# Reordered TensorE work and reassigned PSUM banks in the `between` phase of attention (key and query projections, forget-gate products, routing transposes)

A Trainium2 kernel in raw Bass, reviewed for correctness before it was run.

## The reference

~~~python
import numpy as np
import jax
import jax.numpy as jnp
def _softmax(x, axis=-1):
    return jax.nn.softmax(x, axis=axis)
def _gelu(x):
    return jax.nn.gelu(x, approximate=True)
def _silu(x):
    return jax.nn.silu(x)
def _sigmoid(x):
    return jax.nn.sigmoid(x)
def _layernorm(x, axis=-1, eps=1e-05):
    m = jnp.mean(x, axis=axis, keepdims=True)
    v = jnp.var(x, axis=axis, keepdims=True)
    return (x - m) / jnp.sqrt(v + eps)
def _scatter_add(tgt, idx, src, axis=0):
    return tgt.at[idx].add(src)
def _segment_sum(src, seg, n):
    return jax.ops.segment_sum(src, seg, n)
kernel_name = 'mk_macaron_d1_jaxref_r4_a06285'
def setup_inputs(seed: int=0):
    np.random.seed(seed)
    _w = jnp.asarray
    def _L0_attn_setup():
        import jax, jax.numpy as jnp
        import numpy as np
        B, N, D, H = (2, 512, 256, 8)
        HD = D // H
        EPS = 1e-06
        def _interleave(a, b):
            return jnp.stack([a, b], axis=2).reshape(a.shape[0], 2 * a.shape[1], a.shape[2], a.shape[3])
        def _l2norm(x):
            return x / jnp.sqrt(jnp.sum(x * x, axis=-1, keepdims=True) + EPS)
        def _dense_rnn(x, Wq, Wk, Wv, Wf1, Wf2, Wbeta, Wog1, Wog2, norm_w, Wo):
            b, n, d = x.shape
            q = jax.nn.silu(x @ Wq)
            k = jax.nn.silu(x @ Wk)
            v = jax.nn.silu(x @ Wv)
            f = x @ Wf1 @ Wf2
            log_f = jax.nn.log_sigmoid(f)
            beta = jax.nn.sigmoid(x @ Wbeta) * 2.0
            shp = (b, n, H, HD)
            q, k, v, log_f = (t.reshape(shp) for t in (q, k, v, log_f))
            k = _l2norm(k)
            k_ = -beta[..., None] * k
            zero = jnp.zeros(shp, x.dtype)
            gk = _interleave(log_f, zero)
            a = _interleave(k_ * jnp.exp(log_f), k_)
            bb = _interleave(k, k)
            kk = _interleave(zero, k)
            vv = _interleave(zero, v)
            qq = _interleave(zero, q)
            seq = tuple((jnp.moveaxis(t, 1, 0) for t in (gk, a, bb, kk, vv, qq)))
            S0 = jnp.zeros((b, H, HD, HD), x.dtype)
            def step(S, inp):
                g, a_t, b_t, k_t, v_t, q_t = inp
                bS = jnp.einsum('bhk,bhkv->bhv', b_t, S)
                S = jnp.exp(g)[..., None] * S + a_t[..., None] * bS[:, :, None, :] + k_t[..., None] * v_t[:, :, None, :]
                o = jnp.einsum('bhk,bhkv->bhv', q_t, S)
                return (S, o)
            _, o = jax.lax.scan(step, S0, seq)
            o = jnp.moveaxis(o, 0, 1)[:, 1::2]
            out = o.reshape(b, n, d)
            gate = x @ Wog1 @ Wog2
            y = out * jax.nn.sigmoid(gate)
            yh = y.reshape(b, n, H, HD)
            yh = yh / jnp.sqrt(jnp.mean(yh * yh, axis=-1, keepdims=True) + EPS)
            y = yh.reshape(b, n, d) * norm_w
            return y @ Wo
        key = jax.random.key(seed)
        ks = jax.random.split(key, 11)
        std = 0.02
        w = lambda k, shape: jax.random.normal(k, shape, dtype=jnp.float32) * std
        return {'x': jax.random.normal(ks[0], (B, N, D), dtype=jnp.float32), 'Wq': w(ks[1], (D, D)), 'Wk': w(ks[2], (D, D)), 'Wv': w(ks[3], (D, D)), 'Wf1': w(ks[4], (D, HD)), 'Wf2': w(ks[5], (HD, D)), 'Wbeta': w(ks[6], (D, H)), 'Wog1': w(ks[7], (D, HD)), 'Wog2': w(ks[8], (HD, D)), 'norm_w': jnp.ones((D,), dtype=jnp.float32), 'Wo': w(ks[9], (D, D))}
    _L0_attn_in = _L0_attn_setup()
    def _L0_ffn_setup():
        import jax, jax.numpy as jnp
        import numpy as np
        TOPK = 2
        key = jax.random.key(seed)
        k0, k1, k2, k3 = jax.random.split(key, 4)
        B, S, H, I, E = (4, 512, 256, 512, 8)
        return {'hidden_states': jax.random.normal(k0, (B, S, H), dtype=jnp.float32), 'w1': jax.random.normal(k1, (E, 2 * I, H), dtype=jnp.float32) * 0.02, 'w2': jax.random.normal(k2, (E, H, I), dtype=jnp.float32) * 0.02, 'router_w': jax.random.normal(k3, (E, H), dtype=jnp.float32) * 0.02}
    _L0_ffn_in = _L0_ffn_setup()
    _d = {'L0_attn_x': _L0_attn_in['x'], 'L0_attn_Wq': _L0_attn_in['Wq'], 'L0_attn_Wk': _L0_attn_in['Wk'], 'L0_attn_Wv': _L0_attn_in['Wv'], 'L0_attn_Wf1': _L0_attn_in['Wf1'], 'L0_attn_Wf2': _L0_attn_in['Wf2'], 'L0_attn_Wbeta': _L0_attn_in['Wbeta'], 'L0_attn_Wog1': _L0_attn_in['Wog1'], 'L0_attn_Wog2': _L0_attn_in['Wog2'], 'L0_attn_norm_w': _L0_attn_in['norm_w'], 'L0_attn_Wo': _L0_attn_in['Wo'], 'L0_ffn_w1': _L0_ffn_in['w1'], 'L0_ffn_w2': _L0_ffn_in['w2'], 'L0_ffn_router_w': _L0_ffn_in['router_w']}
    _x0 = _d['L0_attn_x']
    _d['L0_attn_x'] = jax.random.normal(jax.random.fold_in(jax.random.key(seed), 1), (4, 1024, 256), dtype=_x0.dtype)
    del _x0
    return _d
def reference(L0_attn_x, L0_attn_Wq, L0_attn_Wk, L0_attn_Wv, L0_attn_Wf1, L0_attn_Wf2, L0_attn_Wbeta, L0_attn_Wog1, L0_attn_Wog2, L0_attn_norm_w, L0_attn_Wo, L0_ffn_w1, L0_ffn_w2, L0_ffn_router_w):
    def _L0_attn_ref(x, Wq, Wk, Wv, Wf1, Wf2, Wbeta, Wog1, Wog2, norm_w, Wo):
        import jax, jax.numpy as jnp
        import numpy as np
        B, N, D, H = (2, 512, 256, 8)
        HD = D // H
        EPS = 1e-06
        def _interleave(a, b):
            return jnp.stack([a, b], axis=2).reshape(a.shape[0], 2 * a.shape[1], a.shape[2], a.shape[3])
        def _l2norm(x):
            return x / jnp.sqrt(jnp.sum(x * x, axis=-1, keepdims=True) + EPS)
        def _dense_rnn(x, Wq, Wk, Wv, Wf1, Wf2, Wbeta, Wog1, Wog2, norm_w, Wo):
            b, n, d = x.shape
            q = jax.nn.silu(x @ Wq)
            k = jax.nn.silu(x @ Wk)
            v = jax.nn.silu(x @ Wv)
            f = x @ Wf1 @ Wf2
            log_f = jax.nn.log_sigmoid(f)
            beta = jax.nn.sigmoid(x @ Wbeta) * 2.0
            shp = (b, n, H, HD)
            q, k, v, log_f = (t.reshape(shp) for t in (q, k, v, log_f))
            k = _l2norm(k)
            k_ = -beta[..., None] * k
            zero = jnp.zeros(shp, x.dtype)
            gk = _interleave(log_f, zero)
            a = _interleave(k_ * jnp.exp(log_f), k_)
            bb = _interleave(k, k)
            kk = _interleave(zero, k)
            vv = _interleave(zero, v)
            qq = _interleave(zero, q)
            seq = tuple((jnp.moveaxis(t, 1, 0) for t in (gk, a, bb, kk, vv, qq)))
            S0 = jnp.zeros((b, H, HD, HD), x.dtype)
            def step(S, inp):
                g, a_t, b_t, k_t, v_t, q_t = inp
                bS = jnp.einsum('bhk,bhkv->bhv', b_t, S)
                S = jnp.exp(g)[..., None] * S + a_t[..., None] * bS[:, :, None, :] + k_t[..., None] * v_t[:, :, None, :]
                o = jnp.einsum('bhk,bhkv->bhv', q_t, S)
                return (S, o)
            _, o = jax.lax.scan(step, S0, seq)
            o = jnp.moveaxis(o, 0, 1)[:, 1::2]
            out = o.reshape(b, n, d)
            gate = x @ Wog1 @ Wog2
            y = out * jax.nn.sigmoid(gate)
            yh = y.reshape(b, n, H, HD)
            yh = yh / jnp.sqrt(jnp.mean(yh * yh, axis=-1, keepdims=True) + EPS)
            y = yh.reshape(b, n, d) * norm_w
            return y @ Wo
        return _dense_rnn(x, Wq, Wk, Wv, Wf1, Wf2, Wbeta, Wog1, Wog2, norm_w, Wo)
    def _L0_ffn_ref(hidden_states, w1, w2, router_w):
        import jax, jax.numpy as jnp
        import numpy as np
        TOPK = 2
        orig_shape = hidden_states.shape
        H = orig_shape[-1]
        E = w1.shape[0]
        I = w2.shape[-1]
        dtype = hidden_states.dtype
        x = hidden_states.reshape(-1, H)
        gating = x @ router_w.T
        probs = jax.nn.softmax(gating.astype(jnp.float32), axis=-1)
        topk_weights, selected_experts = jax.lax.top_k(probs, TOPK)
        topk_weights = topk_weights.astype(dtype)
        out = jnp.zeros_like(x)
        for e in range(E):
            ew = jnp.sum(topk_weights * (selected_experts == e), axis=-1, keepdims=True)
            h = x @ w1[e].T
            gate = jax.nn.silu(h[:, :I])
            y = h[:, I:] * gate @ w2[e].T
            out = out + y * ew
        return out.reshape(orig_shape)
    x = L0_attn_x
    x = x + 0.5 * _L0_ffn_ref(_layernorm(x, axis=-1), L0_ffn_w1, L0_ffn_w2, L0_ffn_router_w)
    x = x + _L0_attn_ref(_layernorm(x, axis=-1), L0_attn_Wq, L0_attn_Wk, L0_attn_Wv, L0_attn_Wf1, L0_attn_Wf2, L0_attn_Wbeta, L0_attn_Wog1, L0_attn_Wog2, L0_attn_norm_w, L0_attn_Wo)
    x = x + 0.5 * _L0_ffn_ref(_layernorm(x, axis=-1), L0_ffn_w1, L0_ffn_w2, L0_ffn_router_w)
    return x
_drawn_inputs = setup_inputs
def setup_inputs(seed=0):
    import zlib
    import numpy as np
    out = dict(_drawn_inputs(seed))
    spreads = {'L0_attn_norm_w': (1.0, 0.2)}
    factors = {'L0_attn_Wf1': 8.0,
     'L0_attn_Wf2': 8.0,
     'L0_attn_Wbeta': 23.453,
     'L0_attn_Wog1': 8.0,
     'L0_attn_Wog2': 8.0,
     'L0_ffn_w1': 8.0,
     'L0_ffn_w2': 8.0,
     'L0_ffn_router_w': 8.0}
    for name, (base, spread) in spreads.items():
        noise = np.random.default_rng([zlib.crc32(name.encode()), seed]).standard_normal(out[name].shape)
        drawn = base * np.exp(spread * noise) if base else spread * noise
        out[name] = jnp.asarray(drawn.astype(out[name].dtype))
    for name, factor in factors.items():
        out[name] = (out[name] * factor).astype(out[name].dtype)
    return out
~~~

## The kernel before

This version passed the check below.

Parts that the change does not touch are left out, as marked.

~~~python
import math
import numpy as np
from contextlib import ExitStack
from dataclasses import dataclass
import concourse.bass as bass
from concourse import mybir
F32 = mybir.dt.float32
I32 = mybir.dt.int32
U32 = mybir.dt.uint32
ALU = mybir.AluOpType
ACT = mybir.ActivationFunctionType
AX = mybir.AxisListType
P = 128
BATCH, SEQ, DIM = 4, 1024, 256
TOKENS = BATCH * SEQ
KCH = DIM // P
EXPERTS, INNER, TOPK = 8, 512, 2
TILES = TOKENS // P
ICH = INNER // P
LN_EPS = 1e-5
SLOTS = TOKENS * TOPK // P + EXPERTS - 1
PAIRS = SLOTS // 2
assert SLOTS == 2 * PAIRS + 1
SPARE_TILES = EXPERTS - 1
AHEAD = 10
READY = 4
ROOM = TOKENS + P
XS_SPARE = EXPERTS * ROOM
XS_ROWS = XS_SPARE + SPARE_TILES * P
XW = DIM + 4
SUM_ROWS = TOKENS + P
GROUPS = 4
GT = TOKENS // P // GROUPS
LEAD, CHOSEN = 2, GROUPS - 1
HEADS, HD = 8, 32
HQ = P // HD
CHAINS = (HEADS // HQ) * BATCH
RANK = 32
EPS = 1e-6
CT = 16
SUB = 2 * CT
UN = 16
PT = CT * UN
PASSES = SEQ // PT
GS = CT + 1
LEVELS = (8, 4, 2, 1)
LW, RW = 16, 24
LOW, PAIR = 3, 2
FE = 12 * CT // 2
E_OFF = [0]
for _T in LEVELS[:LOW]:
    E_OFF.append(E_OFF[-1] + UN * (8 // _T) * (2 * _T + 1))
HS = 33 * SUB
FG = 2 * RANK + HEADS
# ... lines 55 to 92 left out
CONSTS = {"ident": P, "lower": P, "ones": P, "row": 64 + 2 * EXPERTS + TOKENS // P + SLOTS, "part": 1 + GT, "headsum": P, "headcol": HD}
SHARED = sum(w for n, w in CONSTS.items() if not n.startswith("head"))
# ... lines 95 to 117 left out
class Routing(Counting):
# ... lines 119 to 318 left out
    def count_tensor(self, pe, g):
# ... lines 320 to 323 left out
        flat = r.both[:, :, :].rearrange("p i e -> p (i e)")
        pe.matmul(r.p_c[g][0], r.lower[:, :], flat, start=True, stop=True).then_inc(r.s_cnt, 1)
        pe.matmul(r.p_c[g][1], r.ones[:, :], flat, start=True, stop=True).then_inc(r.s_cnt, 1)
def scatter(pool, rows, slot_u, xs, s_scat, tiles=range(GT)):
    for i in tiles:
# ... lines 329 to 408 left out
def ffn_first(nc, tag, x_in, x1, a, xs, pool_sems):
    with ExitStack() as ctx:
        sems = []
        def sb(name, shape, dt=F32):
            return ctx.enter_context(nc.sbuf_tensor(f"{tag}_{name}", shape, dt))
        def sem(name):
            sems.append(ctx.enter_context(nc.semaphore(f"{tag}_{name}")))
            return sems[-1]
        psum = [ctx.enter_context(nc.psum_tensor(f"{tag}_bank{i}", [P, 512], F32)) for i in range(8)]
# ... lines 418 to 495 left out
def ffn_second(nc, tag, a, table, x2, out, xs, pool_sems):
    with ExitStack() as ctx:
        sems = []
        def sb(name, shape, dt=F32):
            return ctx.enter_context(nc.sbuf_tensor(f"{tag}_{name}", shape, dt))
        def sem(name):
            sems.append(ctx.enter_context(nc.semaphore(f"{tag}_{name}")))
            return sems[-1]
        psum = [ctx.enter_context(nc.psum_tensor(f"{tag}_bank{i}", [P, 512], F32)) for i in range(8)]
# ... lines 505 to 592 left out
def experts(nc, sb, sem, psum, a, ident, table, wts, xs, total, pool_sems, first_of, late, rows_ahead, finish=None):
# ... lines 594 to 613 left out
    def early(m, first=0):
        return isinstance(m, int) and m < first + 2
    def tile(m, b):
        return rows_ahead[m] if early(m, ahead - 2) else rows[b][:, :]
# ... lines 618 to 622 left out
    def fetch(eng, copy, m, b, half):
# ... lines 624 to 626 left out
        copy(half_now[half][b][:, :, :], src.rearrange("p e k f -> p (e k) f")).then_inc(s_now[half], 1)
    with nc.Block(no_gpsimd_drain=True) as block:
        @block.sync
        def _(sp):
# ... lines 631 to 661 left out
        def _(pe):
            def turn_rows(m, j, b):
                arrived(pe, m, j, b)
                if not (isinstance(m, int) and m == 0):
                    pe.wait_ge(s_xTs, m)
                for k in range(KCH):
# ... lines 668 to 682 left out
            def down(m, b, e):
                pe.wait_ge(s_act, m + 1)
                if not (isinstance(m, int) and m == 0):
                    pe.wait_ge(s_ys, m)
                for k in range(ICH):
# ... lines 688 to 693 left out
            def step(j, b, last=False):
                m = 2 * j + b
                lead = isinstance(m, int) and m == 0
                if not last:
                    turn_rows(m + 1, j + (b == 1), 1 - b)
# ... lines 699 to 721 left out
            with pe.Fori(full // 2, PAIRS) as j:
                step(j, 0)
                step(j, 1)
            step(PAIRS, 0, last=True)
            down(SLOTS - 1, 0, expert(SLOTS - 1))
        @block.scalar
        def _(act):
            def route(m):
                if at.moments is not None and m == at.moments + 1:
                    act.preload_act_table_set("natural_log_exp_and_others")
                    r.std_scalar(act, g)
# ... lines 733 to 761 left out
            with act.Fori(full // 2 - 1, PAIRS) as j:
                for b in range(2):
                    step(2 * j + b, b)
            step(SLOTS - 1, 0, last=True)
            if finish is not None:
                for b in range(2):
# ... lines 768 to 770 left out
        def _(dve):
# ... lines 772 to 789 left out
            def step(m, j, b, last=False):
# ... lines 791 to 793 left out
                if not last:
                    fetch(dve, dve.tensor_copy, m + 1, 1 - b, 1)
                if not (isinstance(m, int) and m == 0):
                    weigh(m - 1, j if b == 1 else j - 1, 1 - b)
                if not last:
                    meta(m + 1, j + (b == 1), 1 - b)
            def route(m):
                if m == at.stats:
                    dve.wait_ge(late.s_x, 16 * BATCH)
                    dve.wait_ge(late.s_cst, late.constants)
                if at.stats is not None and at.stats <= m < at.stats + 2:
                    for i in range((m - at.stats) * GT // 2, (m - at.stats + 1) * GT // 2):
                        r.stats_vector(dve, late.x, i)
# ... lines 807 to 839 left out
            with dve.Fori((at.ranks + 5) // 2 + 1, PAIRS) as j:
                for b in range(2):
                    step(2 * j + b, j, b)
            step(SLOTS - 1, PAIRS, 0, last=True)
            weigh(SLOTS - 1, PAIRS, 0)
        @block.gpsimd
        def _(pool):
            def step(m, j, b):
                pool.wait_ge(s_ys, m + 1)
                if not (isinstance(m, int) and m == 0):
                    pool.wait_ge(s_out[1 - b], 16 * j if b == 0 else 16 * j + 16)
                pool.sem_inc(s_go, 1)
# ... lines 852 to 889 left out
def attn(nc, x1, x2, xs, w, f_scr, table, pool_sems):
    cst = w
    with ExitStack() as ctx:
        def last(name, shape, dt=F32):
            return ctx.enter_context(nc.sbuf_tensor(f"at_{name}", shape, dt))
        kept = []
        psum = [ctx.enter_context(nc.psum_tensor(f"at_bank{i}", [P, 512], F32)) for i in range(2)]
        wide = ctx.enter_context(nc.psum_tensor("at_wide", [P, 1024], F32))
        psum += [wide[:, 0:512], wide[:, 512:1024]]
        psum += [ctx.enter_context(nc.psum_tensor(f"at_bank{i}", [P, 512], F32)) for i in range(4, 8)]
        wq, wk, wv, wo = (last(n, [P, KCH, DIM]) for n in ("wq", "wk", "wv", "wo"))
        nw, rw = last("nw", [P, KCH]), last("rw", [P, KCH, EXPERTS])
        wcat = last("wcat", [P, KCH, FG])
        wrank = last("wrank", [P, DIM])
        consts, lasting = constants(last, sum(CONSTS.values()))
        ident, headsum, headcol = (lasting[n] for n in ("ident", "headsum", "headcol"))
# ... lines 906 to 913 left out
        lf = ek
        fg = last("fg", [FG, BATCH * PT])
        kept_rows, kept_slots = last("kept_rows", [P, GT, XW]), last("kept_slots", [P, TOPK, GT], U32)
        xT = gt[:, :, :].rearrange("p (k c) t -> p k (c t)", k=KCH)
        S = last("S", [P, CHAINS, HD])
        ta = last("ta", [P, UN, CHAINS, SUB + CT])
        for n in ("w", "const", "init", "stat", "in0", "in1"):
            kept.append(ctx.enter_context(nc.semaphore(f"at_{n}")))
        s_w, s_const, s_init, s_stat, *s_x = kept
        NT = BATCH * PT // P
# ... lines 924 to 937 left out
        def setup_scalar(act):
            act.dma_start(wrank[0:RANK, :], w["wf2"]).then_inc(s_w, 16)
            act.dma_start(wrank[RANK:2 * RANK, :], w["wog2"]).then_inc(s_w, 16)
            act.dma_start(wrank[2 * RANK:FG, :], cst["negsel"]).then_inc(s_w, 16)
            for h in range(2):
                act.wait_ge(s_x[h], 16 * BATCH // 2)
# ... lines 944 to 970 left out
        def emission(tag):
            scope, sems = ExitStack(), []
            def sb(name, shape, dt=F32, at=scope):
                return at.enter_context(nc.sbuf_tensor(f"{tag}_{name}", shape, dt))
            def sem(name):
                sems.append(scope.enter_context(nc.semaphore(f"{tag}_{name}")))
                return sems[-1]
            return scope, sb, sem, sems
        def routing(sb, sem, banks):
            return Routing(table, lasting, sb, sem, banks, rw, ident, [kept_rows], [kept_slots])
        for s in range(PASSES):
            scope, sb, sem, sems = emission(f"pass{s}" if s < PASSES - 1 else "end")
            with scope:
                early = ExitStack()
                first = {"ya": sb("ya", [P, NT, DIM], at=early), "wide4": [sb(f"wide4{i}", [P, 512], at=early) for i in range(4)]}
                early.close()
                a_top, tk = sb("a_top", [P, CHAINS * UN, RW]), sb("tk", [P, HQ, FE])
                fsum = [sb(f"fsum{i}", [P, UN // 4 * FE]) for i in range(2)]
                s_tk = sem("tk")
                with ExitStack() as buffers:
                    def tb(name, shape, dt=F32, at=None):
                        return sb(name, shape, dt, at=at if at is not None else buffers)
                    keyed = decays_and_triangles(tb, sem, psum, s, env, a_top, fsum, tk, s_tk)
                    between(nc, tb, sem, psum, s - 1 if s > 0 else None, s, env, first, routing, keyed, setup if s == 0 else None)
                fetched = {n: sem(n) for n in ("pre", "nxt")}
                invert_and_scan(nc, scope, sb, sem, psum, s, s + 1 if s < PASSES - 1 else None, env, fetched, a_sb, a_top, tk, s_tk, tm)
                clear(nc, sems)
        scope, sb, sem, sems = emission("last")
        with scope:
            first = {"ya": None, "wide4": [sb(f"wide4{i}", [P, 512]) for i in range(4)]}
            between(nc, sb, sem, psum, PASSES - 1, None, env, first, routing)
            clear(nc, sems)
        clear(nc, kept)
QUARTERS = [(g, c) for c in range(2) for g in range(2)]
def both(t, g, c):
    return t[:, g * BATCH + 2 * c:g * BATCH + 2 * c + 2, :].rearrange("p c t -> p (c t)")
def between(nc, sb, sem, psum, prev, nxt, env, z, routing, keyed=None, setup=None):
    (x2, xs, wq, wk, wo, wcat, wrank, ident, headsum, epsk, eps4, k, q, kb, gt, xT, fg, lf, table, pool_sems) = (
        env[n] for n in ("x2 xs wq wk wo wcat wrank ident headsum epsk eps4 k q kb gt xT fg lf table pool_sems").split())
    o, xr, xa, stats, ry = (env[n] for n in ("o", "xr", "xa", "stats", "roots"))
    ya, sqy = z["ya"], z["wide4"]
    lg = sqy
    ends, begins = prev is not None, nxt is not None
    routes = ends and begins
    NT = BATCH * PT // P
    JOBS = [(t, w, g, c) for t, w in ((k, wk), (q, wq)) for g, c in QUARTERS]
    JOB_BANKS = (0, 1, 2, 0, 1, 2, 3, 2)
    BANK_FREE = (0, 0, 0, 1, 2, 3, 0, 6)
    SQUARES = [psum[i] for i in (3, 2, 3, 2)]
    BETAS = [psum[i] for i in (7, 4, 5, 6)]
    def rows(t, n, b, first=0):
        return t[bass.ds(first + b * SEQ + n * PT, PT), :].rearrange("(i p) d -> p i d", p=P)
    with ExitStack() as scope:
        def tb(name, shape, dt=F32):
            return sb(name, shape, dt, at=scope)
        mean, var, rstd, dm = (tb(n, [P, NT]) for n in ("mean", "var", "rstd", "dm"))
        rn, sqk = ([tb(f"{n}{i}", [P, 512]) for i in range(4)] if begins else None for n in ("rn", "sqk"))
        xn = ya
        s_st = sem("st")
        s_var, s_std, s_xn, s_dve, s_tr, s_xt = (sem(n) for n in ("var", "std", "xn", "dve", "tr", "xt"))
        s_fg, s_fgc, s_bt, s_beta = sem("fg"), sem("fgc"), sem("bt"), sem("beta")
        s_mm, s_ev, s_lv, s_rv = sem("mm"), sem("ev"), sem("lv"), sem("rv")
        s_y, s_sqy, s_ssy, s_ly, s_ry, s_yn, s_wo, s_out = (sem("y" + n) for n in ("y", "sq", "ss", "l", "r", "n", "wo", "out"))
        s_f, s_a, s_e, s_l, s_lf, s_zero = (sem(n) for n in ("f", "a", "e", "l", "lf", "lz"))
        s_sq, s_ss, s_n1, s_n2, s_kn, s_bb, s_kb = (sem(n) for n in ("sq", "ss", "n1", "n2", "kn", "bb", "kb"))
        r = None
        if routes:
            small = [psum[3][:, i * P:i * P + GT * EXPERTS] for i in (0, 2, 3)]
            r = routing(lambda n, sh, dt=F32: sb("r_" + n, sh, dt, at=scope), sem, (psum[0:2], small[0:1], [(small[1], small[2])]))
        with nc.Block() as block:
            @block.sync
            def _(sp):
                stores = 0
                if setup is not None:
                    setup.sync(sp)
                if ends:
                    for b in range(BATCH):
                        sp.wait_ge(s_out, 2 * b + 2)
                        sp.dma_start(rows(x2, prev, b), xr[:, 2 * b:2 * b + 2, :]).then_inc(s_st, 16)
                        stores += 16
                if begins:
                    keyed.sync(sp)
                if stores:
                    sp.wait_ge(s_st, stores)
            @block.gpsimd
            def _(pool):
                if ends:
                    for j, (g, c) in enumerate(QUARTERS):
                        pool.wait_ge(s_y, j + 1)
                        pool.tensor_tensor(sqy[j][:, :], both(o, g, c), both(o, g, c), ALU.mult).then_inc(s_sqy, 1)
                if begins:
                    for j, (g, c) in enumerate(QUARTERS):
                        pool.wait_ge(s_ev, j + 1)
                        pool.tensor_tensor(sqk[j][:, :], both(k, g, c), both(k, g, c), ALU.mult).then_inc(s_sq, 1)
                    pool.wait_ge(s_ev, 8)
                    for n in range(CHAINS):
                        if n in keyed.first_of:
                            pool.wait_ge(s_kb, keyed.first_of[n] + 1)
                        keyed.gpsimd(pool, n)
            @block.tensor
            def _(pe):
                def job(j):
                    t, w, g, c = JOBS[j]
                    if BANK_FREE[j] > 0:
                        pe.wait_ge(s_ev, BANK_FREE[j])
                    if j == 6 and routes:
                        pe.wait_ge(r.s_rows, 1)
                    for kc in range(KCH):
                        i = pe.matmul(psum[JOB_BANKS[j]][:, :], w[:, kc, g * P:(g + 1) * P], xT[:, kc, c * 512:(c + 1) * 512],
                                      start=(kc == 0), stop=(kc == KCH - 1))
                    i.then_inc(s_mm, 1)
                if setup is not None:
                    pe.wait_ge(setup.s_const, 16)
                for first in (0, 2):
                    for j in range(first, first + 2) if ends else ():
                        pe.wait_ge(s_sqy, j + 1)
                        pe.matmul(psum[4 + j][:, :], headsum[:, :], sqy[j][:, :], start=True, stop=True).then_inc(s_ssy, 1)
                    for i in range(2 * first, 2 * first + 4) if begins else ():
                        pe.wait_ge(s_xn, i + 1)
                        if i >= 2:
                            pe.wait_ge(s_xt, i - 1)
                        for c in range(KCH):
                            t = pe.transpose(psum[i % 2][:, c * P:(c + 1) * P], xn[:, i, c * P:(c + 1) * P], ident[:, :])
                        t.then_inc(s_tr, 1)
                if begins:
                    if setup is not None:
                        pe.wait_ge(setup.s_w, setup.loads)
                    for c in range(2):
                        pe.wait_ge(s_xt, NT // 2 * (c + 1))
                        for kc in range(KCH):
                            t = pe.matmul(psum[2 + c][0:FG, :], wcat[:, kc, :], xT[:, kc, c * 512:(c + 1) * 512],
                                          start=(kc == 0), stop=(kc == KCH - 1))
                        t.then_inc(s_fg, 1)
                if ends:
                    for i in range(NT):
                        b, half = i // 2, i % 2
                        if i % (NT // 2) == 0:
                            pe.wait_ge(s_yn, 2 + 2 * (i // (NT // 2)))
                        if i >= 2:
                            pe.wait_ge(s_out, i - 1)
                        for g in range(2):
                            t = pe.matmul(psum[i % 2][:, 0:DIM], o[:, g * BATCH + b, half * P:(half + 1) * P], wo[:, g, :], start=(g == 0), stop=(g == 1))
                        t.then_inc(s_wo, 1)
                if begins:
                    pe.wait_ge(s_fgc, 2)
                    for j, (g, c) in enumerate(QUARTERS):
                        if ends:
                            pe.wait_ge(s_ly, j + 1)
                        pe.matmul(psum[4 + j][:, :], wrank[0:RANK, g * P:(g + 1) * P], fg[0:RANK, c * 512:(c + 1) * 512],
                                  start=True, stop=True).then_inc(s_f, 1)
                if routes:
                    r.gate_tensor(pe, 0)
                if begins:
                    for j in range(4):
                        job(j)
                if routes:
                    r.count_tensor(pe, 0)
                if begins:
                    for j in range(4, 8):
                        job(j)
                    pe.wait_ge(s_beta, 1)
                    pe.wait_ge(s_lf, 4)
                    for first in (0, 2):
                        for j in range(first, first + 2):
                            pe.wait_ge(s_sq, j + 1)
                            if first == 0:
                                pe.wait_ge(s_ev, 7 + j)
                            else:
                                pe.wait_ge(s_n1, j - 1)
                            pe.matmul(SQUARES[j][:, :], headsum[:, :], sqk[j][:, :], start=True, stop=True).then_inc(s_ss, 1)
                        for j in range(first, first + 2):
                            g, c = QUARTERS[j]
                            pe.matmul(BETAS[j][:, :], wrank[2 * RANK:FG, g * P:(g + 1) * P], fg[2 * RANK:FG, c * 512:(c + 1) * 512],
                                      start=True, stop=True).then_inc(s_bb, 1)
                    keyed.tensor(pe)
            @block.scalar
            def _(act):
                def job(j):
                    t, w, g, c = JOBS[j]
                    act.wait_ge(s_mm, j + 1)
                    act.activation(both(t, g, c), psum[JOB_BANKS[j]][:, :], ACT.Silu).then_inc(s_ev, 1)
                def turn(i):
                    act.wait_ge(s_tr, i + 1)
                    act.copy(xT[:, :, i * P:(i + 1) * P], psum[i % 2][:, 0:DIM].rearrange("p (k t) -> p k t", k=KCH)).then_inc(s_xt, 1)
                act.preload_act_table_set("natural_log_exp_and_others")
                if setup is not None:
                    setup.scalar(act)
                if begins:
                    act.wait_ge(s_var, 1)
                    act.activation(rstd[:, :], var[:, :], ACT.Ln).then_inc(s_lv, 1)
                    act.wait_ge(s_lv, 1)
                    act.activation(rstd[:, :], rstd[:, :], ACT.Exp, scale=-0.5).then_inc(s_std, 1)
                def spread(j):
                    act.wait_ge(s_ssy, j + 1)
                    act.activation(ry[j][:, :], psum[4 + j][:, :], ACT.Ln, bias=eps4[:, 0:1], scale=1.0 / HD).then_inc(s_ly, 1)
                def inverse_root(j):
                    act.wait_ge(s_ly, j + 1)
                    act.activation(ry[j][:, :], ry[j][:, :], ACT.Exp, scale=-0.5).then_inc(s_ry, 1)
                def decayed(j):
                    act.wait_ge(s_a, j + 1)
# ... lines 1171 to 1174 left out
                for first in (0, 2):
                    if ends and (first == 0 or not begins):
                        spread(first)
                        spread(first + 1)
                    if begins and ends:
                        act.wait_ge(s_y, first + 2)
                    for i in range(2 * first, 2 * first + 4) if begins else ():
                        turn(i)
                    if ends and first == 2 and begins:
                        spread(2)
                        spread(3)
                    if ends:
                        inverse_root(first)
                        inverse_root(first + 1)
                if begins:
                    for c in range(2):
                        act.wait_ge(s_fg, c + 1)
                        act.copy(fg[:, c * 512:(c + 1) * 512], psum[2 + c][0:FG, :]).then_inc(s_fgc, 1)
                    for j in range(4):
                        if routes and j == 2:
                            r.std_scalar(act, 0)
                        act.wait_ge(s_f, j + 1)
                        act.activation(lg[j][:, :], psum[4 + j][:, :], ACT.Abs).then_inc(s_a, 1)
                if routes:
                    r.turn_scalar(act, 0, spare=lambda i: decayed(i) if i < 4 else log1p(i - 4))
                    r.choose_scalar(act, 0)
                elif begins:
                    for j in range(4):
                        decayed(j)
                    for j in range(4):
                        log1p(j)
                if begins:
                    act.preload_act_table_set("silu_and_others")
                    for j in range(4):
                        job(j)
                    act.wait_ge(s_fgc, 2)
                    act.activation(fg[2 * RANK:FG, :], fg[2 * RANK:FG, :], ACT.Tanh, scale=0.5).then_inc(s_bt, 1)
                    for j in range(4, 8):
                        job(j)
                    act.preload_act_table_set("natural_log_exp_and_others")
                    keyed.open_scalar(act)
                    act.wait_ge(s_lf, 4)
                    for j in range(4):
# ... lines 1218 to 1221 left out
                        if j < 2:
                            keyed.factor(act, j)
                            keyed.sums(act, j)
                    if ends:
                        act.wait_ge(s_st, 16 * BATCH)
                    keyed.scalar(act)
            @block.vector
            def _(dve):
# ... lines 1230 to 1234 left out
                def log_f(j):
                    g, c = QUARTERS[j]
                    dve.wait_ge(s_l, j + 1)
                    dve.scalar_tensor_tensor(
# ... lines 1239 to 1241 left out
                if setup is not None:
                    setup.vector(dve)
                if begins:
                    dve.memset(lf[:, :, :].rearrange("p c (u s) -> p (c u) s", s=GS)[:, :, 0:1], 0.0).then_inc(s_zero, 1)
                    dve.tensor_tensor(mean[:, :], stats[:, :, 1], stats[:, :, 4], ALU.add)
# ... lines 1247 to 1253 left out
                for first in (0, 2):
                    if ends:
                        for g, c in QUARTERS[first:first + 2]:
                            dve.scalar_tensor_tensor(out=both(o, g, c), in0=both(gt, g, c), scalar=1.0, in1=both(o, g, c), op0=ALU.add, op1=ALU.mult).then_inc(s_y, 1)
                    if begins:
                        if first == 0:
                            dve.wait_ge(s_std, 1)
                            refine(dve, link, rstd, var, dm)
                        for i in range(2 * first, 2 * first + 4):
                            dve.tensor_scalar(xn[:, i, :], xa[:, i, :], mean[:, i:i + 1], rstd[:, i:i + 1],
                                              ALU.subtract, ALU.mult).then_inc(s_xn, 1)
                if ends:
                    for j, (g, c) in enumerate(QUARTERS):
                        dve.wait_ge(s_ry, j + 1)
                        dve.tensor_tensor(both(o, g, c), both(o, g, c), ry[j][:, :], ALU.mult).then_inc(s_yn, 1)
                    for i in range(NT + 1):
                        if i < NT:
                            dve.wait_ge(s_wo, i + 1)
                            dve.tensor_tensor(xr[:, i, :], xr[:, i, :], psum[i % 2][:, 0:DIM], ALU.add).then_inc(s_out, 1)
                        if i > 0 and routes:
                            dve.wait_ge(s_out, i)
                            r.stats_vector(dve, xr, i - 1)
                if routes:
# ... lines 1277 to 1280 left out
                    r.logits_vector(dve, 0)
                    r.choose_vector(dve, 0, lambda: log_f(3))
                elif begins:
                    if setup is not None:
                        setup.vector_end(dve)
                    for j in range(4):
                        log_f(j)
                if begins:
                    dve.wait_ge(s_bt, 1)
                    dve.tensor_scalar(fg[2 * RANK:FG, :], fg[2 * RANK:FG, :], 1.0, None, ALU.add).then_inc(s_beta, 1)
                    dve.wait_ge(s_zero, 1)
                    dve.wait_ge(s_lf, 4)
                    dve.wait_ge(s_ev, 5)
                    keyed.decay(dve, 0)
                    keyed.decay(dve, 1)
                    for j, (g, c) in enumerate(QUARTERS):
                        dve.wait_ge(s_n2, j + 1)
                        dve.tensor_tensor(both(k, g, c), both(k, g, c), rn[j][:, :], ALU.mult).then_inc(s_kn, 1)
# ... lines 1299 to 1321 left out
def decays_and_triangles(tb, sem, psum, s, env, a_top, fsum, tk, s_tk):
    (k, kf, kfk, q, kb, qb, lf, eg, ek, mask, headcol, f_scr, a_sb, tm) = (
        env[n] for n in "k kf kfk q kb qb lf eg ek mask headcol f_scr a_sb tm".split())
    HALVES = CHAINS // 2
# ... lines 1326 to 1328 left out
    def quarter(n):
        return QUARTERS.index((n % 2, n // 2 // 2))
    def regroup(sp, n):
        c = chain(n)
# ... lines 1333 to 1352 left out
    HG = UN // 2 * GS
    gx = [psum[i][:, 0:UN * GS].rearrange("p (u s) -> p u s", s=GS) for i in range(2)]
    pmask = [psum[i][:, UN * GS:UN * GS + HG] for i in range(2)]
    E = env["wide"]
    A, A_top, p_f = psum[4:6], psum[6], psum[7]
    s_pm, s_gx, s_gs, s_d, s_f = sem("pm"), sem("gx"), sem("gs"), sem("sub"), sem("fd")
    s_E, s_eg, s_low, s_key = sem("E"), sem("eg"), sem("low"), sem("key")
    s_kf, s_lt, s_pr = sem("kf"), sem("late"), sem("pr")
    s_A, s_At, s_ts, s_go = sem("A"), sem("At"), sem("ts"), sem("ago")
    s_Ae, s_Ate, s_tse = sem("Ae"), sem("Ate"), sem("tse")
    def level(t, l):
        T = LEVELS[l]
# ... lines 1365 to 1367 left out
    def pairs(l, half):
        T = LEVELS[l]
        e = E[:, E_OFF[l] + half * T:E_OFF[l] + half * T + 1]
        return bass.AP(tensor=e.tensor, offset=e.offset, ap=[list(e.ap[0]), [(2 * T + 1) * (8 // T), UN], [2 * T + 1, 8 // T], [1, T], [1, 2]])
    def after(l):
        T = LEVELS[l]
# ... lines 1374 to 1392 left out
    def differences(dve, n):
        b, c = n % 2, chain(n)
        dve.wait_ge(s_gs, n + 1)
        if n >= 2:
            dve.wait_ge(s_E, n - 1)
        for l, T in enumerate(LEVELS[:LOW]):
            dve.tensor_tensor(level(d[b], l).rearrange("p (u m) x -> p u m x", u=UN),
                              around(gx[b], T, 0, 1), around(gs[b][:, :, :], T, T, 0), ALU.subtract)
        dve.wait_ge(s_f, n + 1)
        dve.tensor_tensor(ek[:, c, :].rearrange("p (u s) -> p u s", s=GS),
                          gs[b][:, :, CT:GS].to_broadcast([P, UN, GS]), gx[b], ALU.subtract).then_inc(s_d, 1)
    def keys(dve, n):
# ... lines 1405 to 1408 left out
        for l in (1, 2, 0):
            T = LEVELS[l]
            nb = 8 // T
            if l == 0 and n >= 2:
                dve.wait_ge(s_At, 2 * (n // 2))
            lo, hi = sides(n, l)
# ... lines 1415 to 1432 left out
    def gpsimd(pool, n):
# ... lines 1434 to 1441 left out
        NB = PT // 2
        def planes(inner):
            return bass.AP(tensor=kfk, offset=0, ap=[[(1 + CHAINS) * PT, P], [2, NB]] + inner + [[(1 + c) * PT, 2]])
        pool.wait_ge(s_f, n + 1)
        pool.tensor_tensor(kf, k[:, c, :], fd[b][:, :], ALU.mult).then_inc(s_kf, 1)
        pool.tensor_tensor(late[:, :, :], qb[:, :, c, :].rearrange("p a (n r) -> p a n r", r=2)[:, :, :, 1],
# ... lines 1448 to 1461 left out
    def factor(act, n):
# ... lines 1463 to 1465 left out
        act.activation(fd[b][:, :].rearrange("p (u t) -> p u t", t=CT),
                       lf[:, c, :].rearrange("p (u s) -> p u s", s=GS)[:, :, 1:GS], ACT.Exp).then_inc(s_f, 1)
    def sums(act, n):
        b, c = n % 2, chain(n)
# ... lines 1470 to 1477 left out
    def exps(act, n):
# ... lines 1479 to 1482 left out
        for l in (1, 2, 0):
            T = LEVELS[l]
# ... lines 1485 to 1524 left out
    def tensor(pe):
        def tiles(bank, u0, lo, hi):
            for uu in range(UN // 2):
                for h in range(HQ):
                    r = slice(HD * h, HD * h + HD)
                    t = pe.matmul(bank[r, uu * 2 * RW:(uu + 1) * 2 * RW],
                                  lo[r, u0 + uu, :, :].rearrange("p l c -> p (l c)"),
                                  hi[r, u0 + uu, :, :].rearrange("p l c -> p (l c)"), start=True, stop=True)
            return t
        def one(j, b):
# ... lines 1535 to 1537 left out
            for x in range(4):
                t = pe.matmul(p_f[x * HD:(x + 1) * HD, 0:UN // 4 * FE], headcol[:, :],
                              prod[b][:, x * UN // 4 * FE:(x + 1) * UN // 4 * FE], start=True, stop=True)
            t.then_inc(s_ts, 1)
            pe.wait_ge(s_low, n + 1)
# ... lines 1543 to 1570 left out
def invert_and_scan(nc, scope, sb, sem, psum, s, nxt, env, z, a_sb, a_top, tk, s_tk, tm):
    ident, ta, mask, xT, fg, wv, wrank, v, gt = (env[n] for n in "ident ta mask xT fg wv wrank v gt".split())
    def tb(name, shape):
        return sb(name, shape, at=scope)
    ng = tb("ng", [P, HQ * HS])
    aq = tb("aq", [P, CT, HQ, SUB])
# ... lines 1577 to 1582 left out
    VALUES = [(t, g, c) for t in (v, gt) for g, c in QUARTERS]
    KEYS, GROUPS = 4 * LOW, 6 * LOW
    SIZES = (2, 4, 8, 16)
    SMALL = sum(2 * (2 * m - 1) for m in SIZES[:-1])
    TERMS = ((0, 1, 3, 5, 7, 9, 11, 15, 13), (0, 1, 2, 3, 5, 7, 9, 11, 15, 13))
    FORMED = ((1, 5, 8, 11, 14, 17, 20, 22, 23), (1, 2, 3, 7, 10, 13, 16, 19, 21, 22))
    REUSED = ({7: 1, 8: 2, 10: 3, 12: 4, 14: 5}, {7: 1, 8: 2, 9: 3, 10: 4, 12: 5, 14: 6})
    PARTS = len(TERMS[0])
# ... lines 1591 to 1609 left out
    def runs(n):
        level, gq = place(n)
        T = LEVELS[level]
# ... lines 1613 to 1625 left out
    def inverse(eng):
        n = [0]
        def step(ins):
            n[0] += 1
            ins.then_inc(s_inv, 1)
            if n[0] > 1:
                eng.wait_ge(s_inv, n[0] - 1)
        for size, m in enumerate(SIZES[:-1]):
            if size == 0:
                eng.wait_ge(s_fine, 1)
# ... lines 1636 to 1701 left out
    with nc.Block() as block:
# ... lines 1703 to 1717 left out
        def _(pe):
# ... lines 1719 to 1735 left out
            def total(p, y):
# ... lines 1737 to 1743 left out
                else:
                    H = CT // 2
# ... lines 1746 to 1759 left out
            def gate(j):
                t, g, c = VALUES[j]
                pe.wait_ge(s_vale, j - 3)
                pe.matmul(psum[j][:, :], wrank[RANK:2 * RANK, g * P:(g + 1) * P], fg[RANK:2 * RANK, c * 512:(c + 1) * 512],
                          start=True, stop=True).then_inc(s_val, 1)
            for n in range(KEYS):
                forth(n)
# ... lines 1767 to 1884 left out
def scan(sem, psum, s, env, z, nxt, home0, home1, home2, home3):
    k, q, kb, v, eg, ek, ta, S, ident = (env[n] for n in "k q kb v eg ek ta S ident".split())
    o, xa, stats, s_pre, s_nxt = env["o"], env["xa"], env["stats"], z["pre"], z["nxt"]
    NT = BATCH * PT // P
    HC = CHAINS // 2
    KQ = SUB + CT
    RO = KQ + SUB
# ... lines 1892 to 1897 left out
    ROWS = [(CHAINS, KQ), (CHAINS, SUB), (CHAINS, CT * 2)]
    HALF = (HC, SUB)
# ... lines 1900 to 1914 left out
    STAT = 6
# ... lines 1916 to 1946 left out
    def tensor(pe):
        def step(u, b):
# ... lines 1949 to 1953 left out
            for f in range(2):
# ... lines 1955 to 1960 left out
                tiles(lambda c, r: pe.matmul(b_p[f][r, c, 0:KQ], S[r, ch + c, :], kq[b][r, ch + c, :],
                                             start=(c == 0), stop=False, skip_group_check=True)).then_inc(s_r[f], 1)
            for f in range(2):
                ch = HC * f
# ... lines 1965 to 1968 left out
                tiles(lambda c, r: pe.matmul(b_u[f][r, c * HD:(c + 1) * HD], tu[b][r, ch + c, :], R[f][r, c, :],
                                             start=True, stop=True)).then_inc(s_u[f], 1)
            for f in range(2):
                ch = HC * f
# ... lines 1973 to 1976 left out
                tiles(lambda c, r: pe.matmul(b_p[f][r, c, SUB:RO], U[f][r, c, :], ar[b][r, ch + c, :],
                                             start=False, stop=(c == HC - 1), skip_group_check=True)).then_inc(s_d[f], 1)
            spin(128)
        def spin(columns):
# ... lines 1981 to 2061 left out
def pool_dma_semaphores(nc, ctx, tag):
    return {n: ctx.enter_context(nc.semaphore(f"{tag}_{n}")) for n in ("scat", "late", "out0", "out1")}
def macaron(nc, a, x, out):
    def scratch(name, shape):
        return nc.dram_tensor(name, shape, F32, kind="Internal").ap()
    with ExitStack() as ctx:
# ... lines 2068 to 2071 left out
        def sb(name, shape, dt=F32):
            return ctx.enter_context(nc.sbuf_tensor(f"table_{name}", shape, dt))
        table = Table(sb, lambda n: ctx.enter_context(nc.semaphore(f"table_{n}")), CHOSEN)
# ... lines 2075 to 2090 left out
def kernel(**inputs):
# ... lines 2092 to 2095 left out
    for name, a in layouts({k: np.asarray(v) for k, v in inputs.items()}).items():
        a = np.ascontiguousarray(a)
        arrays[f"in_{name}_dram"] = a
        aps[name] = nc.dram_tensor(f"in_{name}_dram", a.shape, mybir.dt.from_np(a.dtype), kind="ExternalInput").ap()
    out = nc.dram_tensor("out_0_dram", (TOKENS, DIM), F32, kind="ExternalOutput").ap()
# ... lines 2101 to 2104 left out
~~~

## The change

The change fills TensorE idle time in `between`. Each forget-gate product is issued right after a pair of Wo tiles, and the first two key projections run before the routing gate instead of after it. To free a bank for those projections, the routing transposes are packed into the two halves of bank 0. `JOB_BANKS` and `BANK_FREE` are renumbered so that jobs 0 and 1 use banks 1 and 2.

~~~diff
--- before.py
+++ after.py
@@ -1013,10 +1013,10 @@
     ends, begins = prev is not None, nxt is not None
     routes = ends and begins
     NT = BATCH * PT // P
     JOBS = [(t, w, g, c) for t, w in ((k, wk), (q, wq)) for g, c in QUARTERS]
-    JOB_BANKS = (0, 1, 2, 0, 1, 2, 3, 2)
-    BANK_FREE = (0, 0, 0, 1, 2, 3, 0, 6)
+    JOB_BANKS = (1, 2, 0, 1, 0, 2, 3, 2)
+    BANK_FREE = (0, 0, 0, 1, 3, 2, 0, 6)
     SQUARES = [psum[i] for i in (3, 2, 3, 2)]
     BETAS = [psum[i] for i in (7, 4, 5, 6)]
     def rows(t, n, b, first=0):
         return t[bass.ds(first + b * SEQ + n * PT, PT), :].rearrange("(i p) d -> p i d", p=P)
@@ -1035,9 +1035,9 @@
         s_sq, s_ss, s_n1, s_n2, s_kn, s_bb, s_kb = (sem(n) for n in ("sq", "ss", "n1", "n2", "kn", "bb", "kb"))
         r = None
         if routes:
             small = [psum[3][:, i * P:i * P + GT * EXPERTS] for i in (0, 2, 3)]
-            r = routing(lambda n, sh, dt=F32: sb("r_" + n, sh, dt, at=scope), sem, (psum[0:2], small[0:1], [(small[1], small[2])]))
+            r = routing(lambda n, sh, dt=F32: sb("r_" + n, sh, dt, at=scope), sem, ([psum[0][:, i * DIM:(i + 1) * DIM] for i in range(2)], small[0:1], [(small[1], small[2])]))
         with nc.Block() as block:
             @block.sync
             def _(sp):
                 stores = 0
@@ -1078,8 +1078,15 @@
                     for kc in range(KCH):
                         i = pe.matmul(psum[JOB_BANKS[j]][:, :], w[:, kc, g * P:(g + 1) * P], xT[:, kc, c * 512:(c + 1) * 512],
                                       start=(kc == 0), stop=(kc == KCH - 1))
                     i.then_inc(s_mm, 1)
+                def forget(j):
+                    g, c = QUARTERS[j]
+                    pe.wait_ge(s_fgc, 2)
+                    if ends:
+                        pe.wait_ge(s_ly, j + 1)
+                    pe.matmul(psum[4 + j][:, :], wrank[0:RANK, g * P:(g + 1) * P], fg[0:RANK, c * 512:(c + 1) * 512],
+                              start=True, stop=True).then_inc(s_f, 1)
                 if setup is not None:
                     pe.wait_ge(setup.s_const, 16)
                 for first in (0, 2):
                     for j in range(first, first + 2) if ends else ():
@@ -1110,20 +1117,21 @@
                             pe.wait_ge(s_out, i - 1)
                         for g in range(2):
                             t = pe.matmul(psum[i % 2][:, 0:DIM], o[:, g * BATCH + b, half * P:(half + 1) * P], wo[:, g, :], start=(g == 0), stop=(g == 1))
                         t.then_inc(s_wo, 1)
+                        if begins and i % 2 == 1:
+                            forget(i // 2)
+                if begins and not ends:
+                    for j in range(4):
+                        forget(j)
                 if begins:
-                    pe.wait_ge(s_fgc, 2)
-                    for j, (g, c) in enumerate(QUARTERS):
-                        if ends:
-                            pe.wait_ge(s_ly, j + 1)
-                        pe.matmul(psum[4 + j][:, :], wrank[0:RANK, g * P:(g + 1) * P], fg[0:RANK, c * 512:(c + 1) * 512],
-                                  start=True, stop=True).then_inc(s_f, 1)
+                    job(0)
+                    job(1)
                 if routes:
                     r.gate_tensor(pe, 0)
                 if begins:
-                    for j in range(4):
-                        job(j)
+                    job(2)
+                    job(3)
                 if routes:
                     r.count_tensor(pe, 0)
                 if begins:
                     for j in range(4, 8):
~~~

## The check

The check is the build for the chip, then a run in the instruction-level simulator with its race detector on. The run must end, and the outputs must be finite and agree with the reference within bounds. The ways it can end:

A. it passes
B. a data race: two accesses to the same memory (SBUF, PSUM or DRAM) that nothing orders, a PSUM bank conflict among them
C. a semaphore race: a wait that different increments can meet, or an increment or clear that is not ordered with a wait and can change what the wait sees
D. deadlock or hang: instructions wait on each other for ever, whether the build finds the cycle, the simulator stops, or the run times out
E. NaN or inf turns up in an output or on the way
F. wrong values: finite, but they differ from the reference by more than the check allows
G. a read of memory that was never written or still holds another tile's data, or an access out of bounds
H. the build refuses the kernel: no space, an operand or instruction that the hardware rules do not allow, or a check of the builder such as low-precision accumulation
I. the chip stops the program with an error

## The review, before the run

The riskiest case is a middle pass, where `ends`, `begins` and `routes` all hold. TensorE order is now: headsum products and transposes, fg products, eight Wo tiles with `forget(0..3)` after the odd ones, `job(0)`, `job(1)`, `gate_tensor`, `job(2)`, `job(3)`, `count_tensor`, jobs 4 to 7.

**Bank 1, Wo tile 7 against `job(0)`.** This place deserves the least trust.
- Wo tile i writes `psum[i % 2][:, 0:DIM]`, so tile 7 is in bank 1. VectorE reads it in `dve.tensor_tensor(xr[:, i, :], xr[:, i, :], psum[i % 2][:, 0:DIM], ALU.add).then_inc(s_out, 1)`, which brings `s_out` to 8.
- `JOB_BANKS[0]` is now 1 and `BANK_FREE[0]` is 0, so `job(0)` waits for nothing and overwrites all 512 columns of bank 1.
- The last TensorE waits before it are `pe.wait_ge(s_out, i - 1)` at i = 7, which is `s_out >= 6`, then `s_fgc >= 2` and `s_ly >= 4` in `forget(3)`.
- `s_out >= 6` covers the reads of tiles 0 to 5. `s_ly` and `s_fgc` come from ScalarE work that does not depend on VectorE's tile 7 add.
- Nothing therefore orders the read of tile 7 before the write of `job(0)`. Only the duration of `forget(3)` separates them.
- Previously `gate_tensor` stood between. Its input needs statistics of every `xr` tile, so it came after all eight `s_out` increments. Moving `job(0)` ahead removed that implicit order.

**Bank 0, routing transposes.** The two buffers were `psum[0:2]`, two banks. They are now two halves of `psum[0]`. If `gate_tensor` fills one buffer while ScalarE's `turn_scalar` drains the other, as two buffers suggest, then a TensorE write and a ScalarE read meet in one bank and the same partitions. The Trainium skill's PSUM page says such accesses collide even at disjoint columns. The waits are in lines left out, so this is a second suspicion of the same kind.

**Checked and found safe**
- Bank 2 for `job(1)`: fg chunk 0 is drained before `s_fgc` reaches 2, and `forget` waits for that.
- Bank 0 for `job(2)`: the last gate product needs the last transposed tile, so the bank is drained by then. The old `job(0)` relied on the same thing.
- Later bank reuse: job 3 in bank 1 waits `s_ev >= 1` (job 0). Job 4 in bank 0 waits 3 (job 2). Job 5 in bank 2 waits 2 (job 1). Job 7 in bank 2 waits 6 (job 5). All are right.
- Job 6 in bank 3 keeps its `r.s_rows` wait. `SQUARES` in banks 3 and 2 still wait `s_ev` 7 and 8.
- `dve.wait_ge(s_ev, 5)` before `keyed.decay` still covers banks 0 and 1, whose last jobs are now 4 and 3.
- `forget(j)` writes bank 4 + j after `s_ly >= j + 1`, so the headsum result has been read. `s_f` still gets four increments, in order.
- Deadlock: `forget(0)` waits for `s_fgc` after Wo tile 1. ScalarE reaches the fg copies without any Wo result, so there is no cycle. `job(3)` waited on `s_ev >= 1` before `count_tensor` in the old code too.
- First pass (`begins` only): all transposes are drained by `s_xt >= 8`, so bank 1 is free for `job(0)`. Last pass (`ends` only): no job and no `forget` runs.
- Shapes: `psum[0][:, i * DIM:(i + 1) * DIM]` is 256 columns, enough for two 128-column transposes. Arithmetic is unchanged.

If the overwrite came early in time, `xr` tile 7 would receive projection values and the output would be wrong. The race detector should object to the unordered pair first.

A 5%, B 89%, C 1%, D 1%, E 0.5%, F 2%, G 0.5%, H 0.5%, I 0.5%.

Forecast: B.

## The result

The version failed with a data race.

~~~text
PsumBankConflict: PSUM bank conflict (core 0): DVE READ(at_bank1) and the earlier PE WRITE(at_bank1) both use PSUM bank 1, partitions 0-31, and nothing orders them: the earlier instruction is PE instruction #4310 and engine DVE is only synchronized with PE instructions through #4307. Two engines may not access one 2048-byte PSUM bank within the same 32-partition quadrant at the same time, reads included and whether or not their bytes overlap (here partitions 0-127 on PE and 0-127 on DVE): the bank is one single-ported RAM per partition and the hardware does not arbitrate. On trn2 the NEFF runs to completion and NRT reports TRAINIUM_NC_ERROR_TYPE_PSUM_COLLISION (NRT_EXEC_COMPLETED_WITH_ERR, code 1004), a colliding read can return corrupted data and a colliding Activation or DVE write is mostly dropped; measured for every pairing of a PE write, an Activation read or write and a DVE read or write in one block, clean across quadrants and across banks. Order the two with a semaphore wait, or put them on different banks. (neuron-cc's scheduler fences such pairs, in a pass concourse does not run; Tile serializes the accesses to each PSUM bank.)
Prior Instruction I-7088 :  PE Matmult out=[dt.float32@at_bank1_set:[[512, 128], [1, 512]]] in=[dt.float32@at_gt_set+1024:[[2048, 128], [1, 512]], dt.float32@at_wk_set+256:[[512, 128], [1, 128]]] start_tensor_calc=False stop_tensor_calc=True tile_size=(128, 128) tile_position=(0, 0)  update:S[pass1_mm]++1
Current Instruction I-7830 : DVE TensorTensor wait:S[pass1_ywo]>=8 out=[dt.float32@at_a_sb_set+3840:[[6144, 128], [1, 256]]] in=[dt.float32@at_a_sb_set+3840:[[6144, 128], [1, 256]], dt.float32@at_bank1_set:[[512, 128], [1, 256]]] op=AluOpType.add  update:S[pass1_yout]++1
~~~

## The repair

A later version passed the same check. Against the failing version:

~~~diff
--- before.py
+++ after.py
@@ -1008,20 +1008,20 @@
     (x2, xs, wq, wk, wo, wcat, wrank, ident, headsum, epsk, eps4, k, q, kb, gt, xT, fg, lf, table, pool_sems) = (
         env[n] for n in ("x2 xs wq wk wo wcat wrank ident headsum epsk eps4 k q kb gt xT fg lf table pool_sems").split())
     o, xr, xa, stats, ry = (env[n] for n in ("o", "xr", "xa", "stats", "roots"))
     ya, sqy = z["ya"], z["wide4"]
     lg = sqy
     ends, begins = prev is not None, nxt is not None
     routes = ends and begins
     NT = BATCH * PT // P
     JOBS = [(t, w, g, c) for t, w in ((k, wk), (q, wq)) for g, c in QUARTERS]
-    JOB_BANKS = (1, 2, 0, 1, 0, 2, 3, 2)
-    BANK_FREE = (0, 0, 0, 1, 3, 2, 0, 6)
+    JOB_BANKS = (2, 0, 1, 2, 0, 2, 3, 2)
+    BANK_FREE = (0, 0, 0, 1, 2, 4, 0, 6)
     SQUARES = [psum[i] for i in (3, 2, 3, 2)]
     BETAS = [psum[i] for i in (7, 4, 5, 6)]
     def rows(t, n, b, first=0):
         return t[bass.ds(first + b * SEQ + n * PT, PT), :].rearrange("(i p) d -> p i d", p=P)
     with ExitStack() as scope:
         def tb(name, shape, dt=F32):
             return sb(name, shape, dt, at=scope)
         mean, var, rstd, dm = (tb(n, [P, NT]) for n in ("mean", "var", "rstd", "dm"))
         rn, sqk = ([tb(f"{n}{i}", [P, 512]) for i in range(4)] if begins else None for n in ("rn", "sqk"))
@@ -1030,19 +1030,19 @@
         s_var, s_std, s_xn, s_dve, s_tr, s_xt = (sem(n) for n in ("var", "std", "xn", "dve", "tr", "xt"))
         s_fg, s_fgc, s_bt, s_beta = sem("fg"), sem("fgc"), sem("bt"), sem("beta")
         s_mm, s_ev, s_lv, s_rv = sem("mm"), sem("ev"), sem("lv"), sem("rv")
         s_y, s_sqy, s_ssy, s_ly, s_ry, s_yn, s_wo, s_out = (sem("y" + n) for n in ("y", "sq", "ss", "l", "r", "n", "wo", "out"))
         s_f, s_a, s_e, s_l, s_lf, s_zero = (sem(n) for n in ("f", "a", "e", "l", "lf", "lz"))
         s_sq, s_ss, s_n1, s_n2, s_kn, s_bb, s_kb = (sem(n) for n in ("sq", "ss", "n1", "n2", "kn", "bb", "kb"))
         r = None
         if routes:
             small = [psum[3][:, i * P:i * P + GT * EXPERTS] for i in (0, 2, 3)]
-            r = routing(lambda n, sh, dt=F32: sb("r_" + n, sh, dt, at=scope), sem, ([psum[0][:, i * DIM:(i + 1) * DIM] for i in range(2)], small[0:1], [(small[1], small[2])]))
+            r = routing(lambda n, sh, dt=F32: sb("r_" + n, sh, dt, at=scope), sem, (psum[0:2], small[0:1], [(small[1], small[2])]))
         with nc.Block() as block:
             @block.sync
             def _(sp):
                 stores = 0
                 if setup is not None:
                     setup.sync(sp)
                 if ends:
                     for b in range(BATCH):
                         sp.wait_ge(s_out, 2 * b + 2)
@@ -1119,22 +1119,22 @@
                             t = pe.matmul(psum[i % 2][:, 0:DIM], o[:, g * BATCH + b, half * P:(half + 1) * P], wo[:, g, :], start=(g == 0), stop=(g == 1))
                         t.then_inc(s_wo, 1)
                         if begins and i % 2 == 1:
                             forget(i // 2)
                 if begins and not ends:
                     for j in range(4):
                         forget(j)
                 if begins:
                     job(0)
-                    job(1)
                 if routes:
                     r.gate_tensor(pe, 0)
                 if begins:
+                    job(1)
                     job(2)
                     job(3)
                 if routes:
                     r.count_tensor(pe, 0)
                 if begins:
                     for j in range(4, 8):
                         job(j)
                     pe.wait_ge(s_beta, 1)
                     pe.wait_ge(s_lf, 4)
~~~

## Which parts matter

Each of these was run through the same check:

- only the part of the repair at lines 1128 to 1128 (from `job(1)`) of the failing version: read memory that it had not written, or went out of bounds ("RuntimeError: Attempt to read data for psum tensor at_wide (id: 11) accessed memory that's potentially conflicting with /   - ffn1_bank2 (line 417, ")
- only the part of the repair at lines 1132 to 1132 (from `job(2)`) of the failing version: failed with a data race ("PsumBankConflict: PSUM bank conflict (core 0): Activation READ(at_wide) and the earlier PE WRITE(at_wide) both use PSUM bank 2, partitions 0-31, and nothing orders them: the earlier instruction is PE instruction #1728 and engine Activation is only synchronized with PE instructions through #1726. Two engines may not access one 2048-byte PSUM bank within the same 32-partition quadrant at the same time, reads included and whether or not their bytes overlap (here partitions 0-127 on PE and 0-127 on Activation): the bank is one single-ported RAM per partition")
- the repair without its part at lines 1039 to 1039 (from `r = routing(lambda n, sh, dt=F32: sb("r_" + n, sh, dt, at=scope), sem,`) of the failing version: failed with a data race ("PsumBankConflict: PSUM bank conflict (core 0): Activation READ(at_bank0) and the earlier PE WRITE(at_bank0) both use PSUM bank 0, partitions 0-31, and nothing orders them: the earlier instruction is PE instruction #4314 and engine Activation is only synchronized with PE instructions through #4312. Two engines may not access one 2048-byte PSUM bank within the same 32-partition quadrant at the same time, reads included and whether or not their bytes overlap (here partitions 0-127 on PE and 0-127 on Activation): the bank is one single-ported RAM per partiti")
- the repair without its part at lines 1128 to 1128 (from `job(1)`) of the failing version: failed with a data race ("PsumBankConflict: PSUM bank conflict (core 0): Activation READ(at_bank0) and the earlier PE WRITE(at_bank0) both use PSUM bank 0, partitions 0-31, and nothing orders them: the earlier instruction is PE instruction #1728 and engine Activation is only synchronized with PE instructions through #1726. Two engines may not access one 2048-byte PSUM bank within the same 32-partition quadrant at the same time, reads included and whether or not their bytes overlap (here partitions 0-127 on PE and 0-127 on Activation): the bank is one single-ported RAM per partiti")
- the repair without its part at lines 1132 to 1132 (from `job(2)`) of the failing version: read memory that it had not written, or went out of bounds ("RuntimeError: Attempt to read data for psum tensor at_bank0 (id: 9) accessed memory that's partially uninitialized")
- only the part of the repair at lines 1017 to 1018 (from `JOB_BANKS = (1, 2, 0, 1, 0, 2, 3, 2)`) of the failing version: failed with a data race, as before

## Why

**The fault.** In a middle pass, Wo tile i goes to `psum[i % 2][:, 0:DIM]`. With `NT` = 4 · 256 / 128 = 8, the last tile, i = 7, lies in bank 1. VectorE drains it in `dve.tensor_tensor(xr[:, i, :], xr[:, i, :], psum[i % 2][:, 0:DIM], ALU.add).then_inc(s_out, 1)`.

The change places `job(0)` after the Wo loop and `forget(3)`, sends it to bank 1 with `JOB_BANKS = (1, 2, 0, 1, 0, 2, 3, 2)`, and gives it no wait because `BANK_FREE[0]` is 0. TensorE's last wait on VectorE's adds is `pe.wait_ge(s_out, i - 1)` at i = 7, that is `s_out >= 6`, which covers tiles 0 to 5. The waits in `forget(3)`, on `s_fgc` and `s_ly`, concern ScalarE. Nothing holds `job(0)` until tile 7 has been read.

**The message.** The read waits `S[pass1_ywo]>=8`, so it is tile 7. The write goes to bank 1, takes `at_gt_set+1024` and `at_wk_set+256`, updates `pass1_mm` and has `stop_tensor_calc=True`, so it is the second matmul of `job(0)`. The numbers fit: #4307 is the second matmul of Wo tile 7, #4308 is `forget(3)`, and #4309 and #4310 are `job(0)`. VectorE knows TensorE only through #4307.

In the version before, jobs in banks 0 and 1 followed `r.gate_tensor(pe, 0)`, and that version passed. The gate supplied the missing order, apparently because it needs the statistics of every `xr` tile. Its body is left out.

**A second fault.** The change also packed the two routing transpose buffers into halves of bank 0. The repair without its part at line 1039 still races: a ScalarE read of bank 0 against PE #4314, with ScalarE synchronized through #4312. If each tile takes two transposes, #4311 and #4312 are the first tile after `job(0)`, and #4313 and #4314 are the next tile in the other half. On that reading ScalarE can drain one half while TensorE fills the other half of the same bank.

**What the repair does.**
- The tables put `job(0)` in bank 2. Its fg chunk has been drained by `pe.wait_ge(s_fgc, 2)` in `forget`, so no further wait is needed.
- `job(1)` moves behind the gate, because it now uses bank 0. Before the gate, bank 0 may still hold Wo tile 6, whose read `s_out >= 6` does not cover. `job(2)`, in bank 1, is behind the gate as well.
- `BANK_FREE` follows the new owners: job 4 waits for 2 (job 1 in bank 0) and job 5 for 4 (job 3 in bank 2).
- Line 1039 gives the transposes two banks again.

This cures both faults, since accesses that lacked an order no longer share a bank.

**The part runs.** The tables alone still race, but the message is not printed. The original pair should be gone, since `job(0)` is in bank 2. `job(1)` in bank 0 ahead of the gate, and the packed transposes, both remain as possible causes. The four runs that split lines 1128 and 1132 prove little about the fault: each issues `job(1)` either twice or never. Twice gives a race on its bank, and never gives a read of data that no job wrote. They show that the two lines are one move.

**Not settled.** The failing run stopped at its first report, so the packed transposes were not seen to race in that exact version. Keeping the failing tables and adding, where `ends` holds (in the first pass nothing raises `s_out`), a wait for `s_out >= 8` before `job(0)` would order the first pair but not the second; not run.

## On a chip

Yes, it can do harm: the PSUM skill page says that a TensorE write and a VectorE access to one bank and quadrant at once raise `PSUM_COLLISION`, end with status 1004 and can return wrong data. Apart from a collision, by the code, if `job(0)` lands first, VectorE adds key-projection values into tile 7 of `xr`. Whether the two would meet in time on a chip was not run.

## The review in hindsight

The forecast was right, and so was the named pair. The deciding step was to count the last wait: "`pe.wait_ge(s_out, i - 1)` at i = 7, which is `s_out >= 6`", set beside a `BANK_FREE[0]` of 0 and the parity that puts tile 7 in bank 1. It then checked that `s_ly` and `s_fgc` come from ScalarE and cannot stand in for `s_out`. It also saw that "Moving `job(0)` ahead removed that implicit order", which the repair respects by keeping every job in banks 0 and 1 behind the gate.

The second suspicion, the transposes in two halves of bank 0, was held as conditional because the waits are in lines left out. The run of the repair without line 1039 bears it out. No real flaw shows in the review.

## What to carry to other kernels

When TensorE work is moved earlier, list for each bank it writes the last access by each other engine, and find the wait that covers that access on its final trip. A wait of the form "two tiles back" leaves the last two reads uncovered at the end of the loop. Work that used to stand in between may have been the only order, so a `BANK_FREE` of 0 has to be proved again after each move. Two buffers packed into one PSUM bank on the same partitions are no longer a double buffer, because the bank and quadrant, not the columns, must be kept apart.
